# A change to a kernel

A Trainium2 kernel in raw Bass. Each change is traced through the code before it is run; then its result is given, and at the end why.

## The inputs

From the reference program:

~~~python
kernel_name = 'mk_prb_d1_jaxref_r8_3d9be5'
~~~

The reference program's inputs, by name, type and shape:

~~~text
L0_attn_x: float32 [16, 256, 128]
L0_attn_Wq: float32 [8, 8]
L0_attn_Wk: float32 [8, 8]
L0_attn_Wv: float32 [8, 8]
L0_ffn_gate_w: float32 [128, 16]
L0_ffn_gate_b: float32 [16]
L0_ffn_w1: float32 [16, 128, 176]
L0_ffn_b1: float32 [16, 176]
L0_ffn_w3: float32 [16, 128, 176]
L0_ffn_b3: float32 [16, 176]
L0_ffn_w2: float32 [16, 176, 128]
L0_ffn_b2: float32 [16, 128]
L0_ffn_sw1: float32 [128, 352]
L0_ffn_sb1: float32 [352]
L0_ffn_sw3: float32 [128, 352]
L0_ffn_sb3: float32 [352]
L0_ffn_sw2: float32 [352, 128]
L0_ffn_sb2: float32 [128]
~~~

## The kernel

This version passes the check below. Parts that the changes do not touch are left out, as marked.

~~~python
import concourse.bass as bass
from concourse import mybir
from contextlib import ExitStack
ALU = mybir.AluOpType
ACT = mybir.ActivationFunctionType
AX = mybir.AxisListType
F32 = mybir.dt.float32
F32R = mybir.dt.float32r
BF16 = mybir.dt.bfloat16
I32 = mybir.dt.int32
U32 = mybir.dt.uint32
P = 128
C, T = 16, 256
N = C * T
NT = N // P
GT = 4
NG = NT // GT
GW = GT * P
QT = 2 * GT
POOLED = (4, 5)
HT = NT // 2
H, D = 16, 8
NE, F = 16, 176
FH = F // 2
FP = 96
SP3 = 112
F2 = 2 * F
SF = 352
SCH = [(0, 128), (128, 128), (256, 96)]
NB = len(SCH)
NS = (2 * N + NE * (P - 1)) // P
UN = 20
FULL = 17
HELD = 4
BEHIND = 6
EHELD = 8
NP = (NS + 1) // 2
UP_BANK = (0, 2)
X_BANK, AT_BANK, DN_BANK = (2, 5), 7, (6, 4)
ROW = P + 16
TOK, CWT = P + 1, P + 2
RS = N // P + 1
ND = NS - 2 * N // P
NSL = NE * RS + ND
NZ = NE + ND
PB = 8
PP = P // PB
NZC = (NZ + PB - 1) // PB * PB
CL, NC = 2, NT // 2
YX = 8
DONE = (HT, HT + 8, HT + 12, HT + 14, NT)
LV = len(DONE) + 1
TAIL = tuple((c, 2) for c in range(0, C - 2, 2)) + ((C - 2, 1), (C - 1, 1))
LOOP_ADDS = (0, 1, 2, 3, 4)
TAIL_PE = 5
TAIL_DVE = (6, 7, 8)
ADD_AT = tuple(range(64, 84))
COVER = tuple((2 * t * P + NE * (P - 1)) // P for t in DONE)
FETCH = {67: (0,), 69: (1,), 71: (2,), 73: (3,)}
FINAL = {6: 3, 7: 4, 8: 5}
NW = 11
KEPT = 5
WP = P - 1
EARLY = ((2, 3), (5, 6))
EG = 7
G_BANK = (4, 7)
PACE_UP = {0: 4, 1: 5, 4: 6, 14: 8, 18: 9, 20: 10, 23: 11, 25: 12, 27: 13, 42: 16, 43: 17, 48: 18, 49: 19, 54: 20, 56: 21, 58: 22, 59: 23, 62: 24}
PACE_Y = {12: 1, 17: 2, 22: 3, 28: 4, 29: 5, 34: 6, 35: 7, 37: 8}
PACE_Z = {10: 1, 16: 2, 39: 4, 46: 5, 52: 6}
EPS = 1e-5
BIG = 3.0e38
WQ = NE * F2 // NW
NBIAS = NE * F2
K_ID, K_BLK, K_U, K_ONE = 0, 128, 256, 384
K_REV = 512
K_SLOT = K_REV + NE
K_EOFF = K_SLOT + 1
K_TOK = K_EOFF + NE
K_TOK2 = K_TOK + NT
K_PAD = K_TOK2 + NT
K_RND = K_PAD + NZC
K_STEP = K_RND + LV * NE
K_GW = K_STEP + LV * NE
K_GB = K_GW + NE
K_SB = K_GB + NE
K_HL = K_SB + 2 * NB
KW = K_HL + NE
WARM = 9
NY = 2 * N + NZ * P
class Chain:
    def __init__(self, eng, sem):
        self.eng, self.sem, self.base, self.n = eng, sem, 0, 0
    def did(self, ins):
        ins.then_inc(self.sem, 1)
        self.n += 1
    def sync(self, ins=None):
        if ins is not None:
            self.did(ins)
        self.eng.wait_ge(self.sem, self.base + self.n)
    def turn(self, start, it, per):
        self.base, self.n = start + it * per, 0
    def after(self, total):
        self.base, self.n = 0, total
def build(nc, d):
    ctx = ExitStack()
    with ctx:
        def sb(name, shape, dt=F32):
            return ctx.enter_context(nc.sbuf_tensor(name, shape, dt))
        def sem(name):
            return ctx.enter_context(nc.semaphore(name))
        xslot = nc.dram_tensor("xslot", (NSL * P, ROW), F32).ap()
        ydram = nc.dram_tensor("ydram", (NY, P), F32).ap()
        vdram = nc.dram_tensor("vdram", (1, C * P), F32).ap()
        bdram = nc.dram_tensor("bdram", (2, NBIAS), F32).ap()
        wdram = nc.dram_tensor("wdram", (1, NBIAS), F32).ap()
# ... lines 116 to 118 left out
        X = sb("X", [P, NT, P])
        XR = sb("XR", [P, NT, ROW])
# ... lines 121 to 145 left out
        w13l = sb("w13l", [P, NE * F2], F32R)
        rxh = sb("rxh", [P, 4, P], F32R)
        rxl = sb("rxl", [P, 4, P], F32R)
        sc = sb("sc", [P, NT * H])
        sd = sb("sd", [P, C, 2 * H])
# ... lines 151 to 174 left out
        def landing(c, w):
            flat, n = (XR[:].rearrange("p t r -> p (t r)"), c) if c < YX else (xnT, c - YX)
            return flat[:, n * 2 * CL * P:(n + w) * 2 * CL * P].rearrange("p (t k e) -> p t k e", k=2, e=P)
        RX = fw[:, 0:UN * ROW].rearrange("p (u r) -> p u r", r=ROW)
        prod_w = prod[:].rearrange("p b w -> p (b w)")
        sg = prod_w[:, 2 * P:2 * P + 4 * F].rearrange("p (b w) -> p b w", b=4)
        ra = sS[:, 0].rearrange("p c w -> p (c w)")[:, 0:4 * F].rearrange("p (b w) -> p b w", b=4)
        yb = fw[:, UN * ROW:UN * (ROW + P)].rearrange("p (u e) -> p u e", e=P)
        turned = sS[:, 1].rearrange("p c w -> p (c w)")[:, 0:8 * P]
        raT = turned[0:FH + 1].rearrange("p (b w) -> p b w", b=2)
        PS = ctx.enter_context(nc.psum_tensor("PS", [P, 8, 512], F32))
        MX, MX2, R1, R2, SUM, CW1, CW2 = range(7)
        ident = kc[:, K_ID:K_ID + P]
        rev_b = kc[:, K_REV:K_REV + NE].rearrange("p (a e) -> p a e", a=1).to_broadcast([P, HT, NE])
        def over_e(col):
            return col.rearrange("p (t a) -> p t a", a=1).to_broadcast([P, HT, NE])
        l_x = [sem(f"l_x{g}") for g in range(NG)]
        l_kc, l_ws, l_sw, l_s2, l_w2, l_b = (sem(n) for n in ("l_kc", "l_ws", "l_sw", "l_s2", "l_w2", "l_b"))
        cd, ca, cp = sem("cd"), sem("ca"), sem("cp")
        k_fz, k_bf, k_wbd, k_mbd, k_bh, k_bl, k_keep, k_warm = (sem(n) for n in ("k_fz", "k_bf", "k_wbd", "k_mbd", "k_bh", "k_bl", "k_keep", "k_warm"))
        d_bst, d_bup, d_fill, d_vs, d_vb = (sem(n) for n in ("d_bst", "d_bup", "d_fill", "d_vs", "d_vb"))
        s_var, s_std, s_rs, s_xn, s_xp, s_tp, s_xt = (sem(n) for n in ("s_var", "s_std", "s_rs", "s_xn", "s_xp", "s_tp", "s_xt"))
        s_gl, s_y, s_pr, s_m2 = (sem(n) for n in ("s_gl", "s_y", "s_pr", "s_m2"))
        s_lg, s_dl, s_ds, s_exg, s_exa, s_v, s_vs = (sem(n) for n in ("s_lg", "s_dl", "s_ds", "s_exg", "s_exa", "s_v", "s_vs"))
        s_cum, s_tot, s_rk, s_em, s_idx, s_cw, s_pad, s_sl, s_slt = (
            sem(n) for n in ("s_cum", "s_tot", "s_rk", "s_em", "s_idx", "s_cw", "s_pad", "s_sl", "s_slt"))
        s_up, s_sg, s_si, s_sm, s_z, s_zc, s_zt, s_za = (sem(n) for n in ("s_up", "s_sg", "s_si", "s_sm", "s_z", "s_zc", "s_zt", "s_za"))
        s_at, s_ax = sem("s_at"), sem("s_ax")
        k_s1, k_r1 = (sem(n) for n in ("k_s1", "k_r1"))
        d_sc = [[[sem(f"d_sc{k}{h}{q}") for q in range(2)] for h in range(2)] for k in range(2)]
        d_rx = [sem(f"d_rx{u}") for u in range(UN // 2)]
        d_y = [sem(f"d_y{u}") for u in range(UN)]
        r_tp, r_xh, r_xl, r_up, r_sg, r_a, r_at, r_att, r_dn, r_y = (
            sem(n) for n in ("r_tp", "r_xh", "r_xl", "r_up", "r_sg", "r_a", "r_at", "r_att", "r_dn", "r_y"))
        d_yl = [sem(f"d_yl{i}") for i in range(len(TAIL))]
        d_o = sem("d_o")
        r_f, r_fs = sem("r_f"), sem("r_fs")
        s_fin, s_l1, s_l2 = sem("s_fin"), sem("s_l1"), sem("s_l2")
        s_land = sem("s_land")
        s_wh, s_wl = sem("s_wh"), sem("s_wl")
        l_wn, k_wn, d_wn, d_wb, d_wa = (sem(n) for n in ("l_wn", "k_wn", "d_wn", "d_wb", "d_wa"))
        s_f1, s_f2 = sem("s_f1"), sem("s_f2")
        s_alt, k_tok = sem("s_alt"), sem("k_tok")
        x_v = d["x"].rearrange("(c p b) e -> p c (b e)", p=P, b=CL)
        out_v = d["out"].rearrange("(c p b) e -> p c (b e)", p=P, b=CL)
        y_v = ydram[0:2 * N, :].rearrange("(p t k) e -> p t k e", t=NT, k=2)
        xs_v = xslot.rearrange("(s p) r -> s p r", p=P)
        def steps(run, between={}):
            for p in range(-1, NP + 2):
                if p in between:
                    between[p]()
                run(p)
        def has(p):
            return 0 <= p < NP
        def width(p):
            return min(2, NS - 2 * p)
        def ups(p, lo, hi):
            return PS[:, UP_BANK[p % 2]:UP_BANK[p % 2] + width(p), lo:hi]
        def x_bank(p):
            return PS[:, X_BANK[p > 0], 0:width(p) * P]
        def z_bank(g):
            return 5 if g < 2 else 4 if g < NG - 1 else 6
        block = ctx.enter_context(nc.Block(no_gpsimd_drain=True))
        @block.sync
        def _(sp):
            def load_x(g):
                sp.dma_start(X[:, g * GT:(g + 1) * GT, :].rearrange("p (c b) e -> p c (b e)", b=CL),
                             x_v[:, g * GT // CL:(g + 1) * GT // CL, :]).then_inc(l_x[g], 16)
            for g in range(2):
                load_x(g)
            sp.dma_start(wneg[:], d["w13"][WP:P, :].rearrange("a (p w) -> (a p) w", p=P)).then_inc(l_wn, 16)
            load_x(2)
            sp.dma_start(kc[:], d["kc"]).then_inc(l_kc, 16)
            load_x(3)
            sp.dma_start(sw13[:], d["sw13"]).then_inc(l_sw, 16)
            for g in range(4, NG):
                load_x(g)
            sp.dma_start(wbd[:].rearrange("p a b -> p (a b)"), d["wqk"]).then_inc(l_ws, 16)
            sp.dma_start(sw2[:, 0:2, :], d["sw2"][0:256, :].rearrange("(c p) n -> p c n", p=P)).then_inc(l_s2, 16)
            sp.dma_start(sw2[0:SP3, 2, :], d["sw2"][256:256 + SP3, :]).then_inc(l_s2, 16)
            sp.dma_start(braw[:], d["biases"]).then_inc(l_b, 16)
            sp.wait_ge(k_wn, 1)
            sp.dma_start(wdram.rearrange("a (p w) -> (a p) w", p=P), wneg[:]).then_inc(d_wn, 16)
            sp.wait_ge(k_fz, 2)
            fz_v = fz.rearrange("p (c w) -> p c w", w=PB * ROW)
            for q in range(NE, NZ, PB):
                n = min(PB, NZ - q)
                sp.dma_start(xs_v[NE * RS + q - NE:NE * RS + q - NE + n].rearrange("s (p b) r -> (s p) (b r)", b=PB),
                             fz_v[0:n * PP, q // PB, :]).then_inc(d_fill, 16)
            sp.wait_ge(d_wn, 16)
            sp.dma_start(w13, wdram.to_broadcast([P, NBIAS])).then_inc(d_wb, 16)
            sp.wait_ge(k_bl, 1)
            for k, part in enumerate((bhi, blo)):
                sp.dma_start(bdram[k].rearrange("(p w) -> p w", p=P), part[:].bitcast(F32)).then_inc(d_bst, 16)
            sp.wait_ge(s_vs, 1)
            sp.dma_start(vdram.rearrange("a (c e) -> (a c) e", c=C), vS[:]).then_inc(d_vs, 16)
            pad = [sp.alloc_register(f"pad{v}") for v in range(HELD)]
            sp.wait_ge(s_pad, 1)
            for e in range(NE):
                if e % HELD == 0:
                    sp.reg_load(pad, padr[0:1, e:e + HELD])
                row = sp.snap(pad[e % HELD], min_val=e * RS * P, max_val=e * RS * P + N)
                sp.dma_start(xslot[bass.ds(row, P), :].rearrange("(p b) r -> p (b r)", b=PB),
                             fz_v[e % PB * PP:(e % PB + 1) * PP, e // PB, :]).then_inc(d_fill, 16)
            sp.wait_ge(d_vs, 16)
            sp.wait_ge(s_idx, 4)
            sp.wait_ge(s_cw, 4)
# ... lines 282 to 288 left out
            def scattered(h):
                for k in range(2):
                    for q in range(2):
                        sp.wait_ge(d_sc[k][h][q], 16 * QT)
            held = [sp.alloc_register(f"slot{v}") for v in range(HELD)]
            def load(j, u, used):
                if j % HELD == 0:
                    n = min(HELD, NS - j)
                    sp.reg_load(held[0:n], emi[1:2, j:j + n])
                if used is not None:
                    sp.wait_ge(d_y[u], 16 * used)
                sl = sp.snap(held[j % HELD], min_val=0, max_val=NSL - 1)
                sp.dma_start(RX[:, u, :], xs_v[bass.ds(sl, 1)].rearrange("s p r -> p (s r)")).then_inc(d_rx[u // 2], 16)
            sp.wait_ge(s_wh, KEPT)
            sp.wait_ge(s_wl, KEPT)
            sp.wait_ge(s_em, 1)
            scattered(0)
# ... lines 306 to 310 left out
            def fetch(i):
                c, w = TAIL[i]
                sp.dma_start(landing(c, w), y_v[:, c * CL:(c + w) * CL, :, :]).then_inc(d_yl[i], 16)
            sp.wait_ge(s_wh, KEPT + 1)
            sp.wait_ge(s_wl, KEPT + 1)
            for u in range(FULL, UN):
                load(u, u, None)
            for j in range(UN, NS):
                load(j, j % UN, j // UN)
                for i in FETCH.get(j, ()):
                    fetch(i)
# ... lines 322 to 324 left out
            def store_added(i):
                c, w = TAIL[i]
                sp.wait_ge(s_l2, 2 * LOOP_ADDS.index(i) + 2)
                sp.dma_start(out_v[:, c:c + w, :],
                             X[:, c * CL:(c + w) * CL, :].rearrange("p (c b) e -> p c (b e)", b=CL)).then_inc(d_o, 16)
# ... lines 330 to 345 left out
        def _(pool):
            ch = Chain(pool, cp)
            def landed(j):
                pool.wait_ge(d_y[j % UN], 16 * (j // UN + 1))
                pool.sem_inc(s_land, 1)
            ch.sync(pool.memset(keep, 1.0))
# ... lines 352 to 371 left out
            for g in POOLED:
                pool.wait_ge(s_rs, g // 2 + 1)
                for t in range(g * GT, (g + 1) * GT):
                    ins = pool.tensor_scalar(XR[:, t, 0:P], X[:, t, :], mv[:, t, 0:1], rstd[:, t:t + 1],
                                             ALU.subtract, ALU.mult)
                ins.then_inc(s_xp, 1)
            pool.wait_ge(d_wb, 16)
# ... lines 379 to 399 left out
            for p in range(NP):
                pool.wait_ge(r_y, p + 1)
                for j in range(2 * p, 2 * p + width(p)):
                    v = j % UN
                    if j >= BEHIND:
                        landed(j - BEHIND)
                    pool.indirect_dma_start(ydram, bass.IndirectOffsetOnAxis(ap=RX[:, v, TOK:TOK + 1].bitcast(I32), axis=0),
                                            yb[:, v, :], None).then_inc(d_y[v], 16)
            for j in range(NS - BEHIND, NS):
                landed(j)
        @block.vector
        def _(dve):
            ch = Chain(dve, cd)
            def stats(g):
                dve.wait_ge(l_x[g], 16)
                for t in range(g * GT, (g + 1) * GT):
                    ins = dve.bn_stats(st[:, t, :], X[:, t, :])
                ch.sync(ins)
                for t in range(g * GT, (g + 1) * GT):
                    ins = dve.bn_aggr(mv[:, t, :], st[:, t, :])
                ins.then_inc(s_var, 1)
            def invert(q):
                dve.wait_ge(s_std, q + 1)
                v = rstd[:, q * QT:(q + 1) * QT]
                dve.reciprocal(v, v).then_inc(s_rs, 1)
            def norm(g):
                dve.wait_ge(s_rs, g // 2 + 1)
                for t in range(g * GT, (g + 1) * GT):
                    ins = dve.tensor_scalar(XR[:, t, 0:P], X[:, t, :], mv[:, t, 0:1], rstd[:, t:t + 1],
                                            ALU.subtract, ALU.mult)
                ins.then_inc(s_xn, 1)
            def half(h):
                return slice(h * HT, (h + 1) * HT)
            def flat(v, h):
                return v[:, half(h)].rearrange("p t e -> p (t e)")
            def first(h):
                v = half(h)
                at = PS[:, G_BANK[h], 0:HT * NE].rearrange("p (t e) -> p t e", e=NE)
                dve.wait_ge(s_gl, (h + 1) * NG // 2)
                ch.sync(dve.tensor_reduce(sm[:, MX, v], at, AX.X, ALU.max))
                dve.tensor_tensor(lg[:, v], at, over_e(sm[:, MX, v]), ALU.subtract).then_inc(s_dl, 1)
                dve.wait_ge(s_dl, h + 1)
                ch.sync(dve.scalar_tensor_tensor(out=eq[:, v], in0=lg[:, v], scalar=0.0, in1=rev_b,
# ... lines 443 to 447 left out
            def second(h):
                v = half(h)
                dve.tensor_reduce(sm[:, MX2, v], lg2[:, v], AX.X, ALU.max).then_inc(s_m2, 1)
                dve.wait_ge(s_m2, h + 1)
                ch.sync(dve.tensor_tensor(eq[:, v], lg2[:, v], over_e(sm[:, MX2, v]), ALU.is_equal))
                ch.sync(dve.tensor_tensor(eq[:, v], eq[:, v], rev_b, ALU.mult))
            def third(h):
                v = half(h)
                ch.sync(dve.tensor_reduce(sm[:, R2, v], eq[:, v], AX.X, ALU.max))
                ch.sync(dve.tensor_tensor(m2[:, v], over_e(sm[:, R2, v]), rev_b, ALU.is_equal))
                ch.sync(dve.tensor_tensor(mbf[:, h], m1[:, v].rearrange("p t e -> p e t"),
                                          m2[:, v].rearrange("p t e -> p e t"), ALU.add))
            def weigh(h):
                v = half(h)
                dve.wait_ge(s_exg, 2 * h + 2)
                ch.sync(dve.tensor_reduce(sm[:, SUM, v], ex[:, v], AX.X, ALU.add))
                dve.reciprocal(XR[:, v, CWT:CWT + 1], sm[:, SUM, v].rearrange("p (t a) -> p t a", a=1)).then_inc(s_cw, 1)
                dve.wait_ge(s_cw, 2 * h + 1)
                dve.tensor_tensor(alt[:, v, 1:2], sm[:, CW2, v].rearrange("p (t a) -> p t a", a=1),
                                  XR[:, v, CWT:CWT + 1], ALU.mult).then_inc(s_cw, 1)
            def rank(h):
                dve.wait_ge(k_keep, 1)
                dve.tensor_tensor_scan(cum[:, h].rearrange("p e t -> p (e t)"), keep.rearrange("p e t -> p (e t)"),
                                       mbf[:, h].rearrange("p e t -> p (e t)"), 0.0, ALU.mult, ALU.add).then_inc(s_cum, 1)
            def index(k, h):
                v = half(h)
                m, r = ((m1, R1), (m2, R2))[k]
                dve.wait_ge(s_rk, h + 1)
                if k:
                    dve.wait_ge(s_idx, 2 * h + k)
                ch.sync(dve.tensor_tensor(eq[:, v], PS[:, 4, h * HT * NE:(h + 1) * HT * NE].rearrange("p (e t) -> p t e", e=NE),
                                          m[:, v], ALU.mult))
                dve.tensor_reduce(idx[:, k, v], eq[:, v], AX.X, ALU.max).then_inc(s_idx, 1)
# ... lines 481 to 508 left out
            dve.wait_ge(k_bh, 1)
            dve.tensor_tensor(blo[:], braw[:], bhi[:].bitcast(F32), ALU.subtract).then_inc(k_bl, 1)
            def slot_table():
                level, ends, left = (se[:, k, :] for k in range(3))
# ... lines 513 to 519 left out
                ch.did(dve.tensor_copy(size[:, 0, :], lv[:, 0, :]))
                ch.did(dve.tensor_tensor(size[:, 1:LV, :], lv[:, 1:LV, :], lv[:, 0:LV - 1, :], ALU.subtract))
                ch.sync(dve.tensor_scalar(left, level, -1.0, float(RS), ALU.mult, ALU.add))
                ch.did(dve.tensor_tensor(lf[:, 1:LV, 0:NE - 1], lf[:, 1:LV, 0:NE - 1], lv[:, 0:LV - 1, 1:NE], ALU.add))
# ... lines 524 to 532 left out
            def final_waits():
                reach = se[0:1, 1, :].rearrange("p (k e) -> p k e", e=NE)[:, LV - len(FINAL):LV, NE - 1:NE]
                dve.tensor_scalar(fin[:].rearrange("p (k j) -> p k j", j=1), reach, 1.0, None, ALU.max).then_inc(s_fin, 1)
            def second_place(h, q):
                v = slice(h * HT + q * QT, h * HT + (q + 1) * QT)
                dve.wait_ge(k_tok, 1)
                dve.wait_ge(d_sc[0][h][q], 16 * QT)
                dve.tensor_copy(XR[:, v, TOK:TOK + 1].bitcast(I32), alt[:, v, 0:1].bitcast(I32)).then_inc(s_alt, 1)
                dve.wait_ge(s_cw, 2 * h + 2)
                dve.tensor_copy(XR[:, v, CWT:CWT + 1], alt[:, v, 1:2]).then_inc(s_alt, 1)
            def slots():
                dve.wait_ge(s_slt, 1)
                dve.tensor_copy(emi[:], PS[0:2, 4, LV * NE:LV * NE + NS]).then_inc(s_em, 1)
            def gated(g, b):
                for c, (_, m) in enumerate(SCH):
                    dve.wait_ge(s_si, g * NB + c + 1)
                    for w in (slice(0, GW // 2), slice(GW // 2, GW)):
                        ins = dve.tensor_tensor(sS[0:m, b, c, w], sS[0:m, b, c, w], sG[0:m, b, c, w], ALU.mult)
                    ins.then_inc(s_sm, 1)
            def gated_up(g, c):
                m, k, b = SCH[c][1], (c + g) % 2, g % 2
                dve.wait_ge(s_sg, g * NB + c + 2 * NB + 1)
                dve.scalar_tensor_tensor(out=sS[0:m, b, c, :], in0=PS[0:m, 2 + k, :], scalar=sbc[0:m, c, 1:2],
                                         in1=sS[0:m, b, c, :], op0=ALU.add, op1=ALU.mult).then_inc(s_sm, 1)
            def add_z(g):
                dve.wait_ge(s_zt, g + 1)
                v = X[:, g * GT:(g + 1) * GT, :].rearrange("p t e -> p (t e)")
                dve.tensor_tensor(v, PS[:, z_bank(g), :], v, ALU.add).then_inc(s_za, 1)
            def attend_product(g, k):
                c = g * 2 + k
                prv = pr[:, c, :].rearrange("p (b h) -> p b h", b=2).rearrange(
                    "p b (h a) -> p b h a", a=1).to_broadcast([P, 2, H, D])
                vbv = Vb[:, c:c + 1, :].rearrange("p a (h e) -> p a h e", h=H).to_broadcast([P, 2, H, D])
                return dve.tensor_tensor(ap[:, k, :].rearrange("p (b h e) -> p b h e", b=2, h=H), prv, vbv, ALU.mult)
            def attend_part(n):
                c = n // 2
                if n % 2 == 0:
                    if c >= 2:
                        dve.wait_ge(s_ax, c - 1)
                    attend_product(c // 2, c % 2).then_inc(s_at, 1)
                else:
                    dve.wait_ge(s_at, c + 1)
                    dve.wait_ge(s_za, c // 2 + 1)
                    v = X[:, c * CL:(c + 1) * CL, :].rearrange("p t e -> p (t e)")
                    dve.tensor_tensor(v, ap[:, c % 2, :], v, ALU.add).then_inc(s_ax, 1)
            def score(g):
                dve.wait_ge(s_y, g + 1)
                if g >= 2:
                    ch.sync()
                dve.tensor_tensor(prod[:, g % 2, :].rearrange("p (t e) -> p t e", t=GT),
                                  PS[:, 6 + g % 2, :].rearrange("p (t e) -> p t e", t=GT),
                                  XR[:, g * GT:(g + 1) * GT, 0:P], ALU.mult).then_inc(s_pr, 1)
            def tally(g):
                dve.wait_ge(s_pr, g + 1)
                ch.did(dve.tensor_reduce(sc[:, g * GT * H:(g + 1) * GT * H],
                                         prod[:, g % 2, :].rearrange("p (r d) -> p r d", d=D), AX.X, ALU.add))
            def split(q):
                dve.wait_ge(s_wh, q + 1)
                for at in (q * WQ, q * WQ + WQ // 2):
                    cols = slice(at, at + WQ // 2)
                    ins = dve.tensor_tensor(w13l[0:WP, cols], w13[0:WP, cols], w13h[0:WP, cols].bitcast(F32), ALU.subtract)
                ins.then_inc(s_wl, 1)
            def shift_scores():
                ch.sync()
                sc_v = sc[:].rearrange("p (c r) -> p c r", c=C)
                ch.sync(dve.tensor_reduce(mxa[:], sc_v.rearrange("p c r -> p r c"), AX.X, ALU.max))
                dve.tensor_tensor(sd[:], sc_v, mxa[:].rearrange("p (a r) -> p a r", a=1).to_broadcast([P, C, 2 * H]),
                                  ALU.subtract).then_inc(s_ds, 1)
            def shares():
                dve.wait_ge(s_exa, 1)
                ch.sync(dve.tensor_reduce(mxa[:], pr.rearrange("p c r -> p r c"), AX.X, ALU.add))
                ch.sync(dve.reciprocal(mxa[:], mxa[:]))
                ch.sync(dve.tensor_tensor(pr, pr,
                                          mxa[:].rearrange("p (a r) -> p a r", a=1).to_broadcast([P, C, 2 * H]), ALU.mult))
                dve.wait_ge(d_vb, 16)
# ... lines 608 to 629 left out
            split(1)
            score(2)
            slot_table()
            second_place(0, 1)
            gated_up(3, 2)
            split(2)
            score(3)
            slots()
            final_waits()
            tally(2)
            score(4)
            tally(3)
            tally(4)
            split(3)
            add_z(2)
            gated_up(4, 0)
            gated_up(4, 1)
            score(5)
            score(6)
            tally(5)
            gated_up(4, 2)
            tally(6)
            score(7)
            tally(7)
            shift_scores()
            split(4)
            add_z(3)
            shares()
            gated_up(5, 0)
            gated_up(5, 1)
            split(5)
            add_z(4)
            gated_up(5, 2)
            split(6)
            gated_up(6, 0)
            split(7)
            gated_up(6, 1)
            second_place(1, 0)
            gated_up(6, 2)
            split(8)
            add_z(5)
            gated_up(7, 0)
            gated_up(7, 1)
            split(9)
            gated_up(7, 2)
            split(10)
            dve.wait_ge(s_wl, NW)
            def run(p):
                if has(p + 1):
                    q, w = 2 * ((p + 1) % 2), width(p + 1)
                    dve.wait_ge(r_xh, p + 2)
                    dve.tensor_tensor(rxl[:, q:q + w, :].rearrange("p b e -> p (b e)"), x_bank(p + 1),
                                      rxh[:, q:q + w, :].rearrange("p b e -> p (b e)").bitcast(F32), ALU.subtract).then_inc(r_xl, 1)
                if has(p):
                    q, w = 2 * (p % 2), width(p)
                    dve.wait_ge(r_sg, p + 1)
                    dve.tensor_tensor(ra[:, q:q + w, :], sg[:, q:q + w, :], ups(p, F, F2), ALU.mult).then_inc(r_a, 1)
                if has(p - 2):
                    w, v = width(p - 2), 2 * (p - 2) % UN
                    dve.wait_ge(r_dn, p - 1)
                    dve.tensor_tensor(yb[:, v:v + w, :], PS[:, DN_BANK[p % 2], 0:w * P].rearrange("p (b e) -> p b e", e=P),
                                      RX[:, v:v + w, CWT:CWT + 1].to_broadcast([P, w, P]), ALU.mult).then_inc(r_y, 1)
            def dense_six():
                add_z(6)
            def add_rows(n):
                i, b, k = LOOP_ADDS[n // 4], n // 2 % 2, n % 2
                c, w = TAIL[i]
                o = X[:, (c + b) * CL:(c + b + 1) * CL, :]
                rows = landing(c, w)[:, b * CL:(b + 1) * CL, k, :]
                if k:
                    dve.wait_ge(s_l1, n // 2 + 1)
                else:
                    dve.wait_ge(d_yl[i], 16)
                dve.tensor_tensor(o, rows, o, ALU.add).then_inc(s_l2 if k else s_l1, 1)
            for p in range(-1, NP + 2):
                if p == 0:
                    dve.wait_ge(s_z, NG - 1)
                if p == 1:
                    second_place(1, 1)
                    dense_six()
                    dve.wait_ge(s_z, NG)
                    dve.memset(turned[64:96], 1.0).then_inc(k_r1, 1)
                if p == 2:
                    add_z(7)
                run(p)
                if 2 <= p < 2 + C:
                    attend_part(2 * p - 4)
                    attend_part(2 * p - 3)
                for n, at in enumerate(ADD_AT):
                    if at // 2 == p:
                        add_rows(n)
            for n, i in enumerate(TAIL_DVE):
                c, w = TAIL[i]
                o = X[:, c * CL:(c + w) * CL, :]
                dve.wait_ge(d_yl[i], 16)
                dve.tensor_tensor(o, landing(c, w)[:, :, 0, :], o, ALU.add).then_inc(s_f1, 1)
                dve.wait_ge(s_f1, n + 1)
                dve.tensor_tensor(o, o, landing(c, w)[:, :, 1, :], ALU.add).then_inc(s_f2, 1)
        @block.scalar
        def _(act):
            def early(n):
                g, c = n // NB, n % NB
                m = SCH[c][1]
                act.wait_ge(s_up, n + 1)
                act.activation(sS[0:m, g, c, :], PS[0:m, EARLY[n % 2][0], :], ACT.Identity, bias=sbc[0:m, c, 0:1]).then_inc(s_sg, 1)
                act.activation(sG[0:m, g, c, :], PS[0:m, EARLY[n % 2][1], :], ACT.Identity, bias=sbc[0:m, c, 1:2]).then_inc(s_sg, 1)
            def silus(g):
                for c, (_, m) in enumerate(SCH):
                    act.wait_ge(s_sg, 2 * (g * NB + c) + 2)
                    act.activation(sS[0:m, g, c, :], sS[0:m, g, c, :], ACT.Silu).then_inc(s_si, 1)
            def shifted_exp(h):
                act.wait_ge(s_dl, h + 1)
                v = slice(h * HT, (h + 1) * HT)
                act.activation(ex[:, v, :].rearrange("p t e -> p (t e)"), lg[:, v, :].rearrange("p t e -> p (t e)"), ACT.Exp).then_inc(s_exg, 1)
            def deviation(q):
                act.wait_ge(s_var, 2 * q + 2)
                act.activation(rstd[:, q * QT:(q + 1) * QT], mv[:, q * QT:(q + 1) * QT, 1], ACT.Sqrt,
                               bias=eps[:, 0:1]).then_inc(s_std, 1)
            def copies(g):
                act.wait_ge(s_tp, g + 1)
                for k in range(2):
                    act.activation(xnT[:, g * GW + k * T:g * GW + (k + 1) * T], PS[:, g % 2, k * T:(k + 1) * T],
                                   ACT.Copy, accum_out=xsum[:, 2 * g + k:2 * g + k + 1]).then_inc(s_xt, 1)
            def second_exp(h):
                act.wait_ge(s_m2, h + 1)
                act.activation(sm[:, CW2, h * HT:(h + 1) * HT], sm[:, MX2, h * HT:(h + 1) * HT], ACT.Exp).then_inc(s_exg, 1)
            def gates(g, c):
                m, b = SCH[c][1], g % 2
                k = (c + g) % 2
                act.wait_ge(s_up, g * NB + c + 1)
                act.activation(sS[0:m, b, c, :], PS[0:m, k, :], ACT.Silu, bias=sbc[0:m, c, 0:1]).then_inc(s_sg, 1)
            def z_copy(g):
                act.wait_ge(s_z, g + 1)
                act.activation(zT[:, g % 2, :], PS[:, z_bank(g), :], ACT.Copy).then_inc(s_zc, 1)
            def high(q):
                if q == 0:
                    act.wait_ge(d_wa, 16)
                cols = slice(q * WQ, (q + 1) * WQ)
                act.activation(w13h[0:WP, cols], w13[0:WP, cols], ACT.Copy).then_inc(s_wh, 1)
            act.wait_ge(k_warm, 1)
            act.activation(eps[:, 1:2], eps[:, 0:1], ACT.Sqrt)
# ... lines 771 to 788 left out
            act.wait_ge(l_b, 16)
            act.activation(bhi[:], braw[:], ACT.Copy).then_inc(k_bh, 1)
            silus(0)
            copies(6)
            copies(7)
            early(5)
            act.wait_ge(k_mbd, 1)
            act.activation(mbd[:], PS[:, 0, 0:P], ACT.Copy).then_inc(k_mbd, 1)
            act.wait_ge(s_v, 1)
            act.activation(vS[:], PS[0:C, 1, 0:P], ACT.Copy).then_inc(s_vs, 1)
            silus(1)
            shifted_exp(1)
            second_exp(1)
            z_copy(0)
            gates(2, 0)
            gates(2, 1)
            z_copy(1)
            gates(2, 2)
            gates(3, 0)
            high(0)
            gates(3, 1)
            high(1)
            gates(3, 2)
            high(2)
            high(3)
            z_copy(2)
            gates(4, 0)
            gates(4, 1)
            gates(4, 2)
            high(4)
            act.wait_ge(s_ds, 1)
            act.activation(pr.rearrange("p c r -> p (c r)"), sd[:].rearrange("p c r -> p (c r)"), ACT.Exp,
                           scale=float(P) ** -0.5).then_inc(s_exa, 1)
            z_copy(3)
            gates(5, 0)
            gates(5, 1)
            high(5)
            z_copy(4)
            gates(5, 2)
            gates(6, 0)
            high(6)
            high(7)
            z_copy(5)
            gates(6, 1)
            gates(6, 2)
            high(8)
            gates(7, 0)
            gates(7, 1)
            high(9)
            gates(7, 2)
            high(10)
            def run(p):
                if has(p + 1):
                    q, w = 2 * ((p + 1) % 2), width(p + 1)
                    act.wait_ge(r_tp, p + 2)
                    act.activation(rxh[:, q:q + w, :].rearrange("p b e -> p (b e)"), x_bank(p + 1),
                                   ACT.Copy).then_inc(r_xh, 1)
                if has(p):
                    q, w = 2 * (p % 2), width(p)
                    act.wait_ge(r_up, p + 1)
                    act.activation(sg[:, q:q + w, :], ups(p, 0, F), ACT.Silu).then_inc(r_sg, 1)
                if has(p - 1):
                    b, w = (p - 1) % 2, width(p - 1)
                    act.wait_ge(r_at, p)
                    if p == 1:
                        act.wait_ge(k_r1, 1)
                    act.activation(raT[0:FH, b, 0:2 * w * P], PS[0:FH, AT_BANK, 0:2 * w * P], ACT.Copy).then_inc(r_att, 1)
            steps(run, {0: lambda: z_copy(6), 1: lambda: z_copy(7)})
            c, w = TAIL[TAIL_PE]
            act.wait_ge(r_f, 1)
            act.activation(X[:, c * CL:(c + w) * CL, :].rearrange("p t e -> p (t e)"), PS[:, 0, :], ACT.Copy).then_inc(r_fs, 1)
            act.wait_ge(r_fs, 1)
            act.dma_start(out_v[:, c:c + w, :],
                          X[:, c * CL:(c + w) * CL, :].rearrange("p (c b) e -> p c (b e)", b=CL)).then_inc(d_o, 16)
            c, w = TAIL[TAIL_DVE[0]]
            act.wait_ge(s_f2, 1)
            act.dma_start(out_v[:, c:c + w, :],
                          X[:, c * CL:(c + w) * CL, :].rearrange("p (c b) e -> p c (b e)", b=CL)).then_inc(d_o, 16)
        @block.tensor
        def _(pe):
            def turn(g):
                if g in POOLED:
                    pe.wait_ge(s_xp, POOLED.index(g) + 1)
                else:
                    pe.wait_ge(s_xn, g + 1 - sum(o < g for o in POOLED))
                if g >= 2:
                    pe.wait_ge(s_xt, 2 * g - 2)
                for t in range(GT):
                    ins = pe.transpose(PS[:, g % 2, t * P:(t + 1) * P], XR[:, g * GT + t, 0:P], ident)
                ins.then_inc(s_tp, 1)
            def bias(h):
                pe.matmul(PS[:, G_BANK[h], 0:HT * NE].rearrange("p (t e) -> p t e", e=NE), kc[0:1, K_ONE:K_ONE + P],
                          gb.rearrange("p (a e) -> p a e", a=1).to_broadcast([1, HT, NE]), start=True, stop=False)
            def logits(g):
                pe.wait_ge(s_xt, 2 * g + 2)
                for t in range(g * GT, (g + 1) * GT):
                    k = t % HT
                    ins = pe.matmul(PS[:, G_BANK[t // HT], k * NE:(k + 1) * NE], xnT[:, t * P:(t + 1) * P], gw, start=False, stop=(k == HT - 1))
                ins.then_inc(s_gl, 1)
            def rank(h):
                at = PS[:, 4, h * HT * NE:(h + 1) * HT * NE].rearrange("p (e t) -> p e t", e=NE)
                pe.wait_ge(k_bf, 1)
                pe.wait_ge(s_cum, h + 1)
                pe.matmul(at, lbf[:], mbf[:, h], start=True, stop=False)
                pe.matmul(at, obf[0:2, :], eob[:].rearrange("p (e a) -> p e a", a=1).to_broadcast([2, NE, HT]), start=False, stop=False)
                if h:
                    pe.matmul(at, obf[:], cum[:, 0, :, HT - 1:HT].to_broadcast([P, NE, HT]), start=False, stop=False)
                pe.matmul(at, obf[:], cum[:, h], start=False, stop=True).then_inc(s_rk, 1)
            def project(g):
                if g >= 2:
                    pe.wait_ge(s_pr, g - 1)
                for t in range(GT):
                    tile = g * GT + t
                    ins = pe.matmul(PS[:, 6 + g % 2, t * P:(t + 1) * P], xnT[:, tile * P:(tile + 1) * P], mbd[:],
                                    start=True, stop=True)
                ins.then_inc(s_y, 1)
            def up(g, c):
                f, m = SCH[c]
                k = (c + g) % 2
                if g == 2 and c < 2:
                    pe.wait_ge(s_sg, 4 * NB - 2)
                else:
                    pe.wait_ge(s_sm, g * NB + c - 1)
                xv = xnT[:, g * GW:(g + 1) * GW]
                pe.matmul(PS[0:m, k, :], sw1[:, f:f + m], xv, start=True, stop=True)
                pe.matmul(PS[0:m, 2 + k, :], sw3[:, f:f + m], xv, start=True, stop=True).then_inc(s_up, 1)
            def early(n):
                f, m = SCH[n % NB]
                if n >= 2:
                    pe.wait_ge(s_sg, 2 * n - 2)
                xv = xnT[:, (n // NB) * GW:(n // NB + 1) * GW]
                pe.matmul(PS[0:m, EARLY[n % 2][0], :], sw1[:, f:f + m], xv, start=True, stop=True)
                pe.matmul(PS[0:m, EARLY[n % 2][1], :], sw3[:, f:f + m], xv, start=True, stop=True).then_inc(s_up, 1)
            def down(g):
                b = g % 2
                pe.wait_ge(s_sm, g * NB + NB)
                if g == 2:
                    pe.wait_ge(s_em, 1)
                elif g and g < NG - 1:
                    pe.wait_ge(s_za, g)
                for c, (_, m) in enumerate(SCH):
                    k = m + (c == NB - 1)
                    ins = pe.matmul(PS[:, z_bank(g), :], sw2[0:k, c, :], sS[0:k, b, c, :], start=(c == 0), stop=(c == NB - 1))
                ins.then_inc(s_z, 1)
            def back(g):
                pe.wait_ge(s_zc, g + 1)
                for t in range(GT):
                    ins = pe.transpose(PS[:, z_bank(g), t * P:(t + 1) * P], zT[:, g % 2, t * P:(t + 1) * P], ident)
                ins.then_inc(s_zt, 1)
            pe.wait_ge(k_warm, 2)
# ... lines 939 to 987 left out
            up(3, 0)
            pe.wait_ge(s_idx, 4)
            for k in range(LV):
                at = PS[:, 4, k * NE:(k + 1) * NE]
                ins = pe.matmul(at, obf[:], cum[:, 0, :, HT - 1], start=True, stop=(k < 2))
                if k >= 2:
                    ins = pe.matmul(at, obf[:], cum[:, 1, :, DONE[k - 1] - HT - 1], start=False, stop=True)
            ins.then_inc(s_tot, 1)
            project(2)
            up(3, 1)
            up(3, 2)
            up(4, 0)
            project(3)
            pe.wait_ge(s_sl, 1)
            pe.matmul(PS[0:2, 4, LV * NE:LV * NE + NS], slf[:], ident[0:NS, 0:NS], start=True, stop=True).then_inc(s_slt, 1)
            project(4)
            up(4, 1)
            down(2)
            project(5)
            project(6)
            back(2)
            up(4, 2)
            project(7)
            down(3)
            up(5, 0)
            back(3)
            up(5, 1)
            down(4)
            up(5, 2)
            back(4)
            up(6, 0)
            down(5)
            up(6, 1)
            back(5)
            up(6, 2)
            up(7, 0)
            up(7, 1)
            up(7, 2)
            pe.wait_ge(s_sm, NG * NB - 1)
            held = [pe.alloc_register(f"expert{v}") for v in range(EHELD)]
            def read_experts(p):
                v, n = 2 * p % EHELD, min(4, NS - 2 * p)
                pe.reg_load(held[v:v + n], emi[0:1, 2 * p:2 * p + n])
            value = {}
            def expert(j):
                value[j] = pe.snap(held[j % EHELD], min_val=0, max_val=(NE - 1) * F2)
                return value[j]
            def run(p):
                if has(p + 1):
                    if has(p):
                        pe.wait_ge(r_xl, p + 1)
                    if p == 0:
                        pe.wait_ge(s_wl, NW)
                    v = 2 * (p + 1)
                    pe.wait_ge(d_rx[v % UN // 2], 32 * (v // UN) + 16 * width(p + 1))
                    for i in range(width(p + 1)):
                        j = v + i
                        ins = pe.transpose(x_bank(p + 1)[:, i * P:(i + 1) * P], RX[:, j % UN, 1:P + 1], ident)
                    ins.then_inc(r_tp, 1)
                if has(p):
                    q = 2 * (p % 2)
                    if p == 0:
                        pe.wait_ge(s_sm, NG * NB)
                        pe.wait_ge(d_bup, 32)
                        pe.wait_ge(l_w2, 16)
                    if not has(p + 1):
                        pe.wait_ge(r_xl, p + 1)
                    for i in range(width(p)):
                        e = expert(2 * p + i)
                        for k, (x, w) in enumerate(((rxh, w13h), (rxl, w13h), (rxh, w13l))):
                            ins = pe.matmul(PS[:, UP_BANK[p % 2] + i, 0:F2], x[:, q + i, :], w[:, bass.ds(e, F2)],
                                            start=(k == 0), stop=(k == 2))
                    ins.then_inc(r_up, 1)
                    if has(p + 1) and p % 2:
                        read_experts(p + 1)
                if has(p - 1):
                    q = 2 * ((p - 1) % 2)
                    pe.wait_ge(r_a, p)
                    if p == 1:
                        pe.wait_ge(s_pr, NG)
                    else:
                        pe.wait_ge(r_att, p - 1)
                    for i in range(width(p - 1)):
                        for k in range(2):
                            ins = pe.transpose(PS[0:FH, AT_BANK, (2 * i + k) * P:(2 * i + k + 1) * P],
                                               ra[:, q + i, k * FH:(k + 1) * FH], ident)
                    ins.then_inc(r_at, 1)
                if has(p - 2):
                    b = p % 2
                    if not has(p - 1):
                        pe.wait_ge(r_att, p - 1)
                    if p == 2:
                        pe.wait_ge(s_za, NG)
                    if p > 3:
                        pe.wait_ge(r_y, p - 3)
                    for i in range(width(p - 2)):
                        e = value.pop(2 * (p - 2) + i)
                        for k in range(2):
                            n = FH + 1 - k
                            ins = pe.matmul(PS[:, DN_BANK[b], i * P:(i + 1) * P], raT[0:n, b, (2 * i + k) * P:(2 * i + k + 1) * P],
                                            w2b[0:n, k * P:NE * F2][:, bass.ds(e, P)], start=(k == 0), stop=(k == 1))
                    ins.then_inc(r_dn, 1)
            read_experts(0)
            def last_two():
                down(7)
                back(6)
            steps(run, {0: lambda: down(6), 1: last_two, 2: lambda: back(7)})
            pe.wait_ge(r_a, NP)
            c, w = TAIL[TAIL_PE]
            pe.wait_ge(d_yl[TAIL_PE], 16)
            at = PS[:, 0, :].rearrange("p (t e) -> p t e", e=P)
            pe.matmul(at, ident, X[:, c * CL:(c + w) * CL, :], start=True, stop=False)
            pe.matmul(at, ident, landing(c, w)[:, :, 0, :], start=False, stop=False)
            pe.matmul(at, ident, landing(c, w)[:, :, 1, :], start=False, stop=True).then_inc(r_f, 1)
def constants():
    import numpy as np
    k = np.zeros((P, KW), np.float32)
    i, j = np.arange(P)[:, None], np.arange(P)[None, :]
    k[:, K_ID:K_ID + P] = i == j
    k[:, K_BLK:K_BLK + P] = i // D == j // D
    k[:, K_U:K_U + P] = -1.0 * (i >= j)
    k[:, K_ONE:K_ONE + P] = 1
    k[:, K_REV:K_REV + NE] = NE - np.arange(NE)
    k[:, K_SLOT] = np.arange(P)
    k[:, K_EOFF:K_EOFF + NE] = np.arange(NE) * (RS * P)
    kb = k.view(np.int32)
    kb[:, K_TOK:K_TOK + NT] = (i * NT + np.arange(NT)[None, :]) * 2
    kb[:, K_TOK2:K_TOK2 + NT] = kb[:, K_TOK:K_TOK + NT] + 1
    b = np.arange(NZC)[None, :]
    kb[:, K_PAD:K_PAD + NZC] = 2 * N + (b // PB * PB + i // PP) * P + i % PP * PB + b % PB
    k[:, K_RND + NE:K_RND + LV * NE] = P - 1
    k[:, K_STEP:K_STEP + LV * NE] = 1
    k[0, K_HL:K_HL + NE] = np.arange(NE) * (RS // 32 * 32 * P)
    k[1, K_HL:K_HL + NE] = np.arange(NE) * (RS % 32 * P)
    k[:, K_STEP + NE - 1:K_STEP + (LV - 1) * NE:NE] = 1 - NE
    return k
def arrays_of(inp):
    import numpy as np
    a = {n: np.asarray(v) for n, v in inp.items()}
    f = "L0_ffn_"
    w13 = np.concatenate([a[f + "w1"], a[f + "w3"]], axis=2)
    b13 = np.concatenate([a[f + "b1"], a[f + "b3"]], axis=1)
    w2 = np.zeros((FP, NE, 2, P), np.float32)
    w2[0:FH] = a[f + "w2"].reshape(NE, 2, FH, P).transpose(2, 0, 1, 3)
    w2[FH, :, 0] = a[f + "b2"]
    kc = constants()
    kc[:, K_GW:K_GW + NE] = a[f + "gate_w"]
    kc[:, K_GB:K_GB + NE] = a[f + "gate_b"]
    for c, (at, m) in enumerate(SCH):
        for k, n in enumerate(("sb1", "sb3")):
            v = a[f + n][at:at + m]
            kc[0:len(v), K_SB + 2 * c + k] = v
    sw2 = np.zeros((256 + SP3, P), np.float32)
    sw2[0:SF] = a[f + "sw2"]
    sw2[SF] = a[f + "sb2"]
    r = {
        "x": a["L0_attn_x"].reshape(N, P),
        "kc": kc,
        "wqk": np.concatenate([np.tile(a["L0_attn_Wq"], (H, H)), np.tile(a["L0_attn_Wk"], (H, H)),
                               np.tile(a["L0_attn_Wv"].T, (H, H))], axis=1),
# ... lines 1148 to 1151 left out
    }
    return {n: np.ascontiguousarray(v) for n, v in r.items()}
def program(nc, arrays):
    d = {n: nc.dram_tensor(f"in_{n}", v.shape, mybir.dt.from_np(v.dtype), kind="ExternalInput").ap()
         for n, v in arrays.items()}
    d["out"] = nc.dram_tensor("out_0", (N, P), F32, kind="ExternalOutput").ap()
    build(nc, d)
def kernel(**inputs):
    import concourse.bacc as bacc
    from concourse.bass_utils import run_bass_kernel_spmd
    arrays = arrays_of(inputs)
    nc = bacc.Bacc("TRN2", target_bir_lowering=False, num_devices=1)
    program(nc, arrays)
    r = run_bass_kernel_spmd(nc, [{f"in_{n}": v for n, v in arrays.items()}], core_ids=[0])
    return r.results[0]["out_0"].reshape(C, T, P)
~~~

## The check

Each version is built for the chip and then run in the instruction-level simulator with its race detector on. The run must end, and the outputs must be finite and agree with the reference within bounds. A version can fail by a data race, a semaphore race, a deadlock, NaN or inf, wrong values, a read of memory that it has not written, or a refusal by the build. The simulator fills memory that was never written with NaN and refuses most reads of bytes that still belong to an earlier tile.

## Change 1, to the kernel above

~~~diff
--- before.py
+++ after.py
@@ -36,7 +36,7 @@
 EHELD = 8
 NP = (NS + 1) // 2
 UP_BANK = (0, 2)
-X_BANK, AT_BANK, DN_BANK = (2, 5), 7, (6, 4)
+X_BANK, AT_BANK, DN_BANK = (2, 5, 5, 5, 5, 6), 7, 4
 ROW = P + 16
 TOK, CWT = P + 1, P + 2
 RS = N // P + 1
@@ -231,7 +231,7 @@
         def ups(p, lo, hi):
             return PS[:, UP_BANK[p % 2]:UP_BANK[p % 2] + width(p), lo:hi]
         def x_bank(p):
-            return PS[:, X_BANK[p > 0], 0:width(p) * P]
+            return PS[:, X_BANK[p if p < 4 else 4 + p % 2], 0:width(p) * P]
         def z_bank(g):
             return 5 if g < 2 else 4 if g < NG - 1 else 6
         block = ctx.enter_context(nc.Block(no_gpsimd_drain=True))
@@ -674,20 +674,22 @@
             gated_up(7, 2)
             split(10)
             dve.wait_ge(s_wl, NW)
+            def low(p):
+                q, w = 2 * (p % 2), width(p)
+                dve.wait_ge(r_xh, p + 1)
+                dve.tensor_tensor(rxl[:, q:q + w, :].rearrange("p b e -> p (b e)"), x_bank(p),
+                                  rxh[:, q:q + w, :].rearrange("p b e -> p (b e)").bitcast(F32), ALU.subtract).then_inc(r_xl, 1)
             def run(p):
-                if has(p + 1):
-                    q, w = 2 * ((p + 1) % 2), width(p + 1)
-                    dve.wait_ge(r_xh, p + 2)
-                    dve.tensor_tensor(rxl[:, q:q + w, :].rearrange("p b e -> p (b e)"), x_bank(p + 1),
-                                      rxh[:, q:q + w, :].rearrange("p b e -> p (b e)").bitcast(F32), ALU.subtract).then_inc(r_xl, 1)
                 if has(p):
                     q, w = 2 * (p % 2), width(p)
                     dve.wait_ge(r_sg, p + 1)
                     dve.tensor_tensor(ra[:, q:q + w, :], sg[:, q:q + w, :], ups(p, F, F2), ALU.mult).then_inc(r_a, 1)
+                if has(p + 2):
+                    low(p + 2)
                 if has(p - 2):
                     w, v = width(p - 2), 2 * (p - 2) % UN
                     dve.wait_ge(r_dn, p - 1)
-                    dve.tensor_tensor(yb[:, v:v + w, :], PS[:, DN_BANK[p % 2], 0:w * P].rearrange("p (b e) -> p b e", e=P),
+                    dve.tensor_tensor(yb[:, v:v + w, :], PS[:, DN_BANK, 0:w * P].rearrange("p (b e) -> p b e", e=P),
                                       RX[:, v:v + w, CWT:CWT + 1].to_broadcast([P, w, P]), ALU.mult).then_inc(r_y, 1)
             def dense_six():
                 add_z(6)
@@ -701,6 +703,7 @@
                 else:
                     dve.wait_ge(d_yl[i], 16)
                 dve.tensor_tensor(o, rows, o, ALU.add).then_inc(s_l2 if k else s_l1, 1)
+            low(0)
             for p in range(-1, NP + 2):
                 if p == 0:
                     dve.wait_ge(s_z, NG - 1)
@@ -837,22 +840,24 @@
             high(9)
             gates(7, 2)
             high(10)
+            def upper(p):
+                q, w = 2 * (p % 2), width(p)
+                act.wait_ge(r_tp, p + 1)
+                act.activation(rxh[:, q:q + w, :].rearrange("p b e -> p (b e)"), x_bank(p), ACT.Copy).then_inc(r_xh, 1)
             def run(p):
-                if has(p + 1):
-                    q, w = 2 * ((p + 1) % 2), width(p + 1)
-                    act.wait_ge(r_tp, p + 2)
-                    act.activation(rxh[:, q:q + w, :].rearrange("p b e -> p (b e)"), x_bank(p + 1),
-                                   ACT.Copy).then_inc(r_xh, 1)
                 if has(p):
                     q, w = 2 * (p % 2), width(p)
                     act.wait_ge(r_up, p + 1)
                     act.activation(sg[:, q:q + w, :], ups(p, 0, F), ACT.Silu).then_inc(r_sg, 1)
+                if has(p + 2):
+                    upper(p + 2)
                 if has(p - 1):
                     b, w = (p - 1) % 2, width(p - 1)
                     act.wait_ge(r_at, p)
                     if p == 1:
                         act.wait_ge(k_r1, 1)
                     act.activation(raT[0:FH, b, 0:2 * w * P], PS[0:FH, AT_BANK, 0:2 * w * P], ACT.Copy).then_inc(r_att, 1)
+            upper(0)
             steps(run, {0: lambda: z_copy(6), 1: lambda: z_copy(7)})
             c, w = TAIL[TAIL_PE]
             act.wait_ge(r_f, 1)
@@ -1032,26 +1037,24 @@
             def expert(j):
                 value[j] = pe.snap(held[j % EHELD], min_val=0, max_val=(NE - 1) * F2)
                 return value[j]
+            def turn_rows(p):
+                if 2 <= p <= 4:
+                    pe.wait_ge(r_xl, p)
+                v = 2 * p
+                pe.wait_ge(d_rx[v % UN // 2], 32 * (v // UN) + 16 * width(p))
+                for i in range(width(p)):
+                    j = v + i
+                    ins = pe.transpose(x_bank(p)[:, i * P:(i + 1) * P], RX[:, j % UN, 1:P + 1], ident)
+                ins.then_inc(r_tp, 1)
             def run(p):
-                if has(p + 1):
-                    if has(p):
-                        pe.wait_ge(r_xl, p + 1)
-                    if p == 0:
-                        pe.wait_ge(s_wl, NW)
-                    v = 2 * (p + 1)
-                    pe.wait_ge(d_rx[v % UN // 2], 32 * (v // UN) + 16 * width(p + 1))
-                    for i in range(width(p + 1)):
-                        j = v + i
-                        ins = pe.transpose(x_bank(p + 1)[:, i * P:(i + 1) * P], RX[:, j % UN, 1:P + 1], ident)
-                    ins.then_inc(r_tp, 1)
                 if has(p):
                     q = 2 * (p % 2)
                     if p == 0:
+                        pe.wait_ge(s_wl, NW)
                         pe.wait_ge(s_sm, NG * NB)
                         pe.wait_ge(d_bup, 32)
                         pe.wait_ge(l_w2, 16)
-                    if not has(p + 1):
-                        pe.wait_ge(r_xl, p + 1)
+                    pe.wait_ge(r_xl, p + 1)
                     for i in range(width(p)):
                         e = expert(2 * p + i)
                         for k, (x, w) in enumerate(((rxh, w13h), (rxl, w13h), (rxh, w13l))):
@@ -1060,6 +1063,8 @@
                     ins.then_inc(r_up, 1)
                     if has(p + 1) and p % 2:
                         read_experts(p + 1)
+                if has(p + 2):
+                    turn_rows(p + 2)
                 if has(p - 1):
                     q = 2 * ((p - 1) % 2)
                     pe.wait_ge(r_a, p)
@@ -1078,19 +1083,20 @@
                         pe.wait_ge(r_att, p - 1)
                     if p == 2:
                         pe.wait_ge(s_za, NG)
-                    if p > 3:
-                        pe.wait_ge(r_y, p - 3)
+                    if p > 2:
+                        pe.wait_ge(r_y, p - 2)
                     for i in range(width(p - 2)):
                         e = value.pop(2 * (p - 2) + i)
                         for k in range(2):
                             n = FH + 1 - k
-                            ins = pe.matmul(PS[:, DN_BANK[b], i * P:(i + 1) * P], raT[0:n, b, (2 * i + k) * P:(2 * i + k + 1) * P],
+                            ins = pe.matmul(PS[:, DN_BANK, i * P:(i + 1) * P], raT[0:n, b, (2 * i + k) * P:(2 * i + k + 1) * P],
                                             w2b[0:n, k * P:NE * F2][:, bass.ds(e, P)], start=(k == 0), stop=(k == 1))
                     ins.then_inc(r_dn, 1)
             read_experts(0)
             def last_two():
                 down(7)
                 back(6)
+            turn_rows(0)
             steps(run, {0: lambda: down(6), 1: last_two, 2: lambda: back(7)})
             pe.wait_ge(r_a, NP)
             c, w = TAIL[TAIL_PE]
~~~

### Trace

1. The diff, hunk by hunk.
 - Constants: `X_BANK` becomes `(2, 5, 5, 5, 5, 6)`, and `DN_BANK` becomes the single bank 4.
 - `x_bank(p)`: index p below 4, otherwise 4 + p%2.
 - Vector: `low(p)` is split out. It runs as `low(0)` before the loop and as `low(p + 2)` after the `ra` product. It touches `rxl`, `rxh`, `r_xh`, `r_xl`. The `yb` product reads bank 4.
 - Scalar: `upper(p)` likewise, with `rxh`, `r_tp`, `r_xh`.
 - Tensor: `turn_rows(p)` runs two steps ahead. Its `r_xl` wait stays only for p = 2..4, and `s_wl` moves to just before the up matmuls of p = 0. Up always waits `r_xl` at p + 1.
 - Tensor down: `r_y` at p - 2 when p > 2, bank 4.

2. Sizes. NS = (8192 + 2032)//128 = 79, NP = 40, width(39) = 1. Row banks: p=0 is 2; p=1,2,3,4 are 5; p=5 is 6; p=6 is 5; p=39 is 6. Up banks: 0,1 for even p and 2,3 for odd p. AT is 7 and down is 4. The steady sets are disjoint. Each index stays within the six-entry tuple, and each row output is at most 256 fp32 in one bank.

3. Is bank 2 free for `turn_rows(0)`? It follows `pe.wait_ge(s_sm, NG * NB - 1)`, which is 23, so `gated_up(7, 1)` is done (k=0, bank 2). `gated_up(7, 2)` reads bank 3 and its gate reads bank 1. Later, up(1) overwrites bank 2 after `r_xl` >= 2, so `low(0)` has read it. Closed at both ends.

4. Is bank 5 free for `turn_rows(1)` at p=-1, which has no `r_xl` wait? Its earlier tenants are z of g=0,1 and the early pairs. `down(3)` waited `s_za` >= 3, so `add_z(0)` and `add_z(1)` finished long before, and the early copies precede the gated products. Bank 5 is free.

5. Reuse of bank 5 within one bank for p=2..4: `if 2 <= p <= 4: pe.wait_ge(r_xl, p)`.
 - p=2 needs `low(1)` done: value 2.
 - p=3 needs `low(2)`: value 3.
 - p=4 needs `low(3)`: value 4.
 Each `low` waits `r_xh`, so the Scalar read is finished too.

6. Reuse from p=5 on, where the wait is gone. Bank 6 at p=5 was last z of g=7. `add_z(7)` reads it, and `run(2)` waited `pe.wait_ge(s_za, NG)` before `run(3)` issues `turn_rows(5)`. For p=6, the previous tenant of bank 5 is p=4. `run(4)` waits `r_xl` >= 5 before up(4), and `turn_rows(6)` comes after that in the same run. At p=39, `run(37)` has waited `r_xl` >= 38, covering `low(37)` in bank 6. The general form, `low(p - 2)` done before `turn_rows(p)`, holds.

7. Can `upper(p + 2)` overwrite `rxh` while up(p) still reads that slot (q = 2*(p%2))? Scalar waits `r_up` >= p + 1 in the same run, before `upper(p + 2)`. The Trainium skill's page on TensorE says matmuls complete in program order, so the increment on the last one covers all of them. `low(p)` also reads `rxh`, and up(p) waited for its `r_xl`. `rxl` inherits this: `low(p + 2)` waits `r_xh` >= p + 3, which follows that `r_up`. Slots 0 and 1 have no reader before their first writes.

8. Down bank 4 for every p. First tenant check: z of g=6 is read by `add_z(6)`, covered by `s_za` >= 8 at p=2. At p=3, down(1) waits `r_y` >= 1, so y(0) is read. At p=41, down(39) waits `r_y` >= 39, so y(38) is read. The old parity wait p - 3 would be short here, but the diff raised it. The read side waits `r_dn` >= p - 1, unchanged.

9. Deadlock over the first trips.
 - `turn_rows(0)`, `upper(0)`, `low(0)` precede all steps and need only rows 0,1.
 - p=-1: rows 2,3 pass through the three engines. Tensor `down(6)` follows, so the Vector wait `s_z` >= 7 at p=0 is met.
 - p=0: up(0) needs `r_xl` 1. `turn_rows(2)` needs `r_xl` 2, given in Vector `run(-1)`. Scalar sg(0), then `upper(2)`; Vector ra(0), then `low(2)`.
 - p=1: `back(6)` needs `s_zc` 7 from `z_copy(6)`, issued before Scalar `run(0)`. `turn_rows(3)` needs `r_xl` 3 from Vector `run(0)`. Vector then does `add_z(6)` and ra(1), `low(3)`.
 - p=2: `turn_rows(4)` needs `r_xl` 4 from Vector `run(1)`; `add_z(7)` follows `back(7)`.
 - p=3: down(1) needs y(0), behind `low(4)`, which needs `turn_rows(4)` from Tensor `run(2)`.
 No edge points forward.

10. A middle trip, p=20: Tensor up(20) needs `low(20)` from Vector `run(18)`. `turn_rows(22)` needs rows 44,45, whose loads wait for rows 24,25 to be scattered; y(12) ran at Vector step 14. AT(19) needs ra(19) and `r_att` 19. down(18) needs y(17), from Vector `run(19)`. The order is consistent. The last trips: at p=38 and 39 `has(p + 2)` is false, and up waits `r_xl` 39 and 40, which `low(38)` and `low(39)` supply.

11. Does the deeper lookahead meet the second scatter? `second_place(1, 1)` sits at Vector p=1, after `run(0)`, which now needs rows 4,5 rather than 2,3. If those loads came after `scattered(1)`, this would be a cycle. The loads of the first rows and `scattered(1)` are in left-out lines 306 to 310. The printed remainder restarts at `range(FULL, UN)` with FULL = 17, so rows 0..16 are loaded there. Only `scattered(0)` precedes in print, and the first half guarantees (4096 - 2032)/128 = 16.1, hence 17 chunks. That the rows precede `scattered(1)` is not printed, though the old order already needed rows 2,3 before p=1.

12. `d_rx` counts: `turn_rows(39)` waits pair 9 for 32*3 + 16 = 112, the same formula as before. A next-lap load of a slot waits on that row's scatter, which follows its transpose, so no other increment can meet the wait early.

13. The moved `s_wl` wait: transposes read only `RX`, which SP loads after `s_wh` and `s_wl` reach KEPT or KEPT + 1. Tensor first reads `w13h` and `w13l` in up(0), after `pe.wait_ge(s_wl, NW)`; each `split` waits `s_wh`. Nothing reads early.

14. Up banks: up(p + 2) overwrites up(p). `run(p + 1)` waits `r_a` >= p + 1, so ra(p) and sg(p) have read it. The final `PS[:, 0, :]` group follows `r_a` >= 40. AT bank 7 keeps its `r_att` waits.

15. Weighing: no fault was met. The riskiest access is `turn_rows(p)` for p >= 5 without its own wait, closed for p=5 by `pe.wait_ge(s_za, NG)` in `run(2)` and from p=6 on by `pe.wait_ge(r_xl, p + 1)` before up in the same run. Next comes the shared down bank, closed by `pe.wait_ge(r_y, p - 2)`. The residual doubt is the unseen load order of step 11, where a deadlock would arise. The forecast is a pass.

Verdict before the run: it passes the check (chance of passing: 91 in 100).

### Result

The version passed the check. It also gave the right result on a Trainium2 chip.

## Why change 1 passed

A near version failed with a data race:

~~~text
PsumBankConflict: PSUM bank conflict (core 0): Activation READ(PS) and the earlier PE WRITE(PS) both use PSUM bank 5, partitions 0-31, and nothing orders them: the earlier instruction is PE instruction #221 and engine Activation is only synchronized with PE instructions through #219.
Prior Instruction I-3100 :  PE Matmult out=[dt.float32@PS_set+2944:[[4096, 128], [1, 128]]] in=[dt.float32@kc_set:[[887, 128], [1, 128]], dt.float32@fw_set+433:[[5632, 128], [1, 128]]] start_tensor_calc=True stop_tensor_calc=True is_transpose=True tile_size=(128, 128) tile_position=(0, 0)  update:S[r_tp]++1
[cut]
~~~

From that version to this one:

~~~diff
--- before.py
+++ after.py
@@ -37,5 +37,5 @@
 NP = (NS + 1) // 2
 UP_BANK = (0, 2)
-X_BANK, AT_BANK, DN_BANK = 5, 7, (6, 4)
+X_BANK, AT_BANK, DN_BANK = (2, 5, 5, 5, 5, 6), 7, 4
 ROW = P + 16
 TOK, CWT = P + 1, P + 2
@@ -232,5 +232,5 @@
             return PS[:, UP_BANK[p % 2]:UP_BANK[p % 2] + width(p), lo:hi]
         def x_bank(p):
-            return PS[:, X_BANK, p % 2 * 2 * P:(p % 2 * 2 + width(p)) * P]
+            return PS[:, X_BANK[p if p < 4 else 4 + p % 2], 0:width(p) * P]
         def z_bank(g):
             return 5 if g < 2 else 4 if g < NG - 1 else 6
@@ -690,5 +690,5 @@
                     w, v = width(p - 2), 2 * (p - 2) % UN
                     dve.wait_ge(r_dn, p - 1)
-                    dve.tensor_tensor(yb[:, v:v + w, :], PS[:, DN_BANK[p % 2], 0:w * P].rearrange("p (b e) -> p b e", e=P),
+                    dve.tensor_tensor(yb[:, v:v + w, :], PS[:, DN_BANK, 0:w * P].rearrange("p (b e) -> p b e", e=P),
                                       RX[:, v:v + w, CWT:CWT + 1].to_broadcast([P, w, P]), ALU.mult).then_inc(r_y, 1)
             def dense_six():
@@ -1039,4 +1039,6 @@
                 return value[j]
             def turn_rows(p):
+                if 2 <= p <= 4:
+                    pe.wait_ge(r_xl, p)
                 v = 2 * p
                 pe.wait_ge(d_rx[v % UN // 2], 32 * (v // UN) + 16 * width(p))
@@ -1082,11 +1084,11 @@
                     if p == 2:
                         pe.wait_ge(s_za, NG)
-                    if p > 3:
-                        pe.wait_ge(r_y, p - 3)
+                    if p > 2:
+                        pe.wait_ge(r_y, p - 2)
                     for i in range(width(p - 2)):
                         e = value.pop(2 * (p - 2) + i)
                         for k in range(2):
                             n = FH + 1 - k
-                            ins = pe.matmul(PS[:, DN_BANK[b], i * P:(i + 1) * P], raT[0:n, b, (2 * i + k) * P:(2 * i + k + 1) * P],
+                            ins = pe.matmul(PS[:, DN_BANK, i * P:(i + 1) * P], raT[0:n, b, (2 * i + k) * P:(2 * i + k + 1) * P],
                                             w2b[0:n, k * P:NE * F2][:, bass.ds(e, P)], start=(k == 0), stop=(k == 1))
                     ins.then_inc(r_dn, 1)
~~~

It could break most easily where row transposes, now two steps ahead, meet the Scalar and Vector reads of earlier rows in one PSUM bank. `X_BANK[p if p < 4 else 4 + p % 2]` puts p=0 in bank 2, p=1 to 4 in bank 5, then alternates 6 and 5. `turn_rows(1)` therefore shares no bank with `upper(0)`. For p=2 to 4, `pe.wait_ge(r_xl, p)` lets `low(p - 1)` finish, and that follows its `r_xh`. For p=5 the last reader of bank 6 is `add_z(7)`, which `pe.wait_ge(s_za, NG)` in `run(2)` covers. From p=6, the `r_xl` wait before up in the `run` that issues `turn_rows(p)` covers `low(p - 2)`, the bank's last reader.

The near version kept every p in bank 5, split by columns. The message's offset 2944 is 5*512+384, the second row of an odd p; `fw_set+433` is 3*144+1, slot 3. Likely this is `turn_rows(1)` against `upper(0)`, which the message does not name: `r_tp` orders Activation only through PE #219, while #221 writes the same bank.

The rule comes from the message and the PSUM page: two engines conflict by bank and quadrant, even at disjoint columns. Once `add_z(7)` has read it, bank 6 is free for p=5 because down moved to bank 4 alone, where `pe.wait_ge(r_y, p - 2)` protects the shared bank. The near version on a chip: not run.

The trace in hindsight. The forecast was right. Steps 5 and 6 decided it: the recount gives `low(1)`, `low(2)`, `low(3)` behind waits 2, 3, 4, `add_z(7)` done before p=5, and `low(p - 2)` from p=6 on. Step 4 matters as much, since `turn_rows(1)` has no `r_xl` wait and is safe only because p=0 sits in bank 2, as steps 2 and 3 count. Step 8 recounts correctly: 39 at p=41 covers y(38). Step 11 rested on left-out load lines, and step 4 partly on unprinted `early` calls; the simulator run settles step 11's deadlock doubt for the checker, and the chip run gave the right result.

To carry over. When transposes into PSUM are moved further ahead, check for each trip that no other engine still reads the same bank, since disjoint columns of one bank do not separate them, and count which wait covers the bank's last reader, including the first trips without a wait.
